# A change to a kernel

A Trainium2 kernel in raw Bass. Each change is traced through the code before it is run; then its result is given, and at the end why.

## The inputs

The reference program's inputs, by name, type and shape:

~~~text
L0_attn_x: float32 [4, 2048, 512]
L0_attn_W_kv_down: float32 [512, 128]
L0_attn_W_k_up: float32 [128, 512]
L0_attn_W_v_up: float32 [128, 512]
L0_attn_W_q: float32 [512, 512]
L0_attn_W_q_rope: float32 [512, 32]
L0_attn_W_k_rope: float32 [128, 32]
L0_attn_W_o: float32 [512, 512]
L0_ffn_W_r: float32 [512, 512]
L0_ffn_W_k: float32 [512, 512]
L0_ffn_W_v: float32 [512, 512]
L0_ffn_mu_r: float32 [512]
L0_ffn_mu_k: float32 [512]
L0_c: float32 [4, 512]
L0_wmod: float32 [512, 3072]
~~~

## The kernel

This version passes the check below. Parts that the changes do not touch are left out, as marked.

~~~python
from contextlib import ExitStack
import concourse.bass as bass
from concourse import mybir
F32 = mybir.dt.float32
F32R = mybir.dt.float32r
BF16 = mybir.dt.bfloat16
ALU = mybir.AluOpType
ACT = mybir.ActivationFunctionType
AX_X = mybir.AxisListType.X
P = 128
NB, T, D = 4, 2048, 512
NH, HD, DR = 16, 32, 32
DC = 128
CH = 512
NCH = NB * T // CH
TCH = T // CH
NC = D // P
TB = CH // P
GH = P // HD
NG = NH // GH
NU = NG * NB
SCALE = (HD + DR) ** -0.5
# ... lines 23 to 26 left out
def waits(eng, *pairs):
    pairs = [(sem, v if isinstance(v, int) else eng.snap(v)) for sem, v in pairs]
    for sem, v in pairs:
        eng.wait_ge(sem, v)
def wait_alone(eng, sem, value, mark):
    eng.wait_ge(sem, value)
    eng.sem_inc(mark, 1)
# ... lines 34 to 37 left out
def setup(nc, keep, dram, scratch, prj):
    with ExitStack() as ctx:
        sb = lambda n, s, d: ctx.enter_context(nc.sbuf_tensor("mod_" + n, s, d))
        sem = lambda n: ctx.enter_context(nc.semaphore("mod_" + n))
# ... lines 42 to 56 left out
        def _(sp):
# ... lines 58 to 64 left out
            sp.dma_start(scratch["gate"], gate[:]).then_inc(gate_stored, 16)
            sp.wait_ge(gate_stored, 16)
        @block.scalar
        def _(act):
# ... lines 69 to 71 left out
            for raw, (hi, lo) in prj["weights"]:
                act.copy(hi[:], raw[:]).then_inc(w_hi, 1)
# ... lines 74 to 88 left out
        def _(dve):
# ... lines 90 to 101 left out
            link(dve.reciprocal(e_t[:], e_t[:]))
            dve.tensor_tensor(s_t[:], c_t[:], e_t[:], ALU.mult).then_inc(s_ready, 1)
# ... lines 104 to 107 left out
            for i, plus in enumerate((0.0, 1.0, 0.0, 1.0)):
                for b in range(NB):
                    dve.tensor_scalar(keep["mod"][:, i, :, b * TCH:(b + 1) * TCH],
                                      ps_col[:, i, :, b:b + 1].broadcast_to([P, NC, TCH]), plus, None, ALU.add)
# ... lines 112 to 114 left out
            link(dve.scalar_tensor_tensor(out=gabs[:], in0=graw[:], scalar=-1.0, in1=graw[:], op0=ALU.mult, op1=ALU.max))
            link(dve.tensor_scalar(graw[:], graw[:], 0.0, 2.0, ALU.is_ge, ALU.mult))
            link(dve.tensor_scalar(graw[:], graw[:], -1.0, None, ALU.add))
            dve.scalar_tensor_tensor(out=gate[:], in0=gabs[:], scalar=0.25, in1=graw[:],
                                     op0=ALU.max, op1=ALU.mult).then_inc(gate_ready, 1)
# ... lines 120 to 156 left out
def projection_buffers(nc, ctx):
    sb = lambda n, s, d: ctx.enter_context(nc.sbuf_tensor("prj_" + n, s, d))
# ... lines 159 to 166 left out
def projection(nc, keep, dram, scratch, prj):
    with ExitStack() as ctx:
        sb = lambda n, s, d: ctx.enter_context(nc.sbuf_tensor("prj_" + n, s, d))
        sem = lambda n: ctx.enter_context(nc.semaphore("prj_" + n))
# ... lines 171 to 181 left out
        q, k = pair("q", [P, NG, CH]), pair("k", [P, NG, CH])
        v_sb = sb("v_sb", [P, NG, TB, P], F32)
# ... lines 184 to 208 left out
        sp_mark, dve_mark = sem("sp_mark"), sem("dve_mark")
        block = ctx.enter_context(nc.Block())
        @block.sync
        def _(sp):
# ... lines 213 to 215 left out
            to = {a: scratch[a].rearrange("(g n) p t -> n p g t", g=NG) for a in ("q_hi", "q_lo", "k_hi", "k_lo")}
            to_v = scratch["v"].rearrange("(g n) p m c -> n p g m c", g=NG)
            to_r = [[scratch[a].rearrange("(g n) p t -> n p g t", g=NG) for a in pr]
                    for pr in (("qr_hi", "kr_hi"), ("qr_lo", "kr_lo"))]
            def body(n, load_x, load_tab):
                if load_x:
                    wait_alone(sp, xn_ready, TB * (n + 1) + TB, sp_mark)
                    sp.dma_start(x_sb[:], x_v[n + 2]).then_inc(x_in, 16)
                wait_alone(sp, hi_ready, len(HI) * n + HI["q3"], sp_mark)
                sp.dma_start(to["q_hi"][n], as_f32(q[0][:])).then_inc(st_q, 16)
                wait_alone(sp, *was_taken("q3", n), sp_mark)
                wait_alone(sp, *was_taken("q2", n), sp_mark)
                wait_alone(sp, *was_taken("q1", n), sp_mark)
                wait_alone(sp, *was_taken("q0", n), sp_mark)
                sp.dma_start(to["q_lo"][n], as_f32(q[1][:])).then_inc(st_q, 16)
                wait_alone(sp, rot_hi, 2 * n + 2, sp_mark)
                if load_tab:
                    sp.dma_start(rot_tab[:], dram["rope"][n + 1]).then_inc(tab_in, 16)
                for j in range(2):
                    sp.dma_start(to_r[0][j][n], as_f32(rot[0][:, j, None, :]).broadcast_to([DR, NG, CH])).then_inc(st_r, 16)
                wait_alone(sp, rot_lo, 2 * n + 2, sp_mark)
                for j in range(2):
                    sp.dma_start(to_r[1][j][n], as_f32(rot[1][:, j, None, :]).broadcast_to([DR, NG, CH])).then_inc(st_r, 16)
                wait_alone(sp, hi_ready, len(HI) * n + HI["k3"], sp_mark)
                sp.dma_start(to["k_hi"][n], as_f32(k[0][:])).then_inc(st_k, 16)
                for g in ("k3", "k2", "k1", "k0"):
                    wait_alone(sp, *was_taken(g, n), sp_mark)
                sp.dma_start(to["k_lo"][n], as_f32(k[1][:])).then_inc(st_k, 16)
                for g in ("v0", "v1", "v2", "v3"):
                    wait_alone(sp, *was_taken(g, n), sp_mark)
# ... lines 246 to 253 left out
        def _(dve):
            for t in taken:
                dve.sem_inc(t, 1)
# ... lines 257 to 265 left out
            def normalise(n, reuse):
                dve.wait_ge(rstd_done, n + 1)
                if reuse:
                    dve.wait_ge(t_ready, NC * n)
                for m in range(TB):
                    dve.tensor_scalar(xn[:, m, :], x_sb[:, m, :], mv[:, m, 0:1], rstd[:, m:m + 1],
                                      ALU.subtract, ALU.mult).then_inc(xn_ready, 1)
            def modulate(n, reuse):
                for c in range(NC):
# ... lines 275 to 277 left out
                    dve.tensor_scalar(h_f[:, c, :], ps_t[:, c, :], keep["mod"][:, 1, c, bass.ds(n, 1)],
                                      keep["mod"][:, 0, c, bass.ds(n, 1)], ALU.mult, ALU.add).then_inc(hf_ready, 1)
            def rotate(g, j, n, reuse):
# ... lines 281 to 284 left out
                dve.tensor_tensor(rot_a[:, j, :], ps[0:DR, b, :], rot_tab[0:DR, :], ALU.mult).then_inc(rot_mul, 1)
                dve.tensor_tensor(rot_b[:, j, :], ps[DR:2 * DR, b, :], rot_tab[DR:2 * DR, :], ALU.mult).then_inc(taken[b], 1)
# ... lines 287 to 297 left out
            def body(n, nxt, reuse):
# ... lines 299 to 306 left out
                if nxt:
                    normalise(n + 1, True)
# ... lines 309 to 318 left out
            normalise(0, False)
# ... lines 320 to 325 left out
        def _(act):
            for s in (st_q, st_k, st_v, st_r):
                act.sem_inc(s, 1)
            def split_h(n, c, reuse):
# ... lines 330 to 332 left out
                act.copy(h[0][:, c, :], h_f[:, c, :]).then_inc(hhi_ready, 1)
            def high_part(g, dst, n, store, per):
# ... lines 335 to 337 left out
                act.copy(dst, ps[:, IDX[g] % 4, :]).then_inc(hi_ready, 1)
            def take_v(m, n):
# ... lines 340 to 342 left out
                act.copy(v_sb[:, :, m, :], ps[:, b, :].rearrange("p (g c) -> p g c", g=NG)).then_inc(taken[b], 1)
            def rotary_high(j, n):
                act.wait_ge(rot_sum, 2 * n + j + 1)
                act.wait_ge(st_r, 64 * n + 1)
                act.copy(rot[0][:, j, :], rot_f[:, j, :]).then_inc(rot_hi, 1)
# ... lines 348 to 441 left out
STEPS = [TB * (j + 1) for j in range(TCH)]
FIRST = [sum(STEPS[:j]) for j in range(TCH)]
NSTEP = sum(STEPS)
# ... lines 445 to 458 left out
def max_pieces(j):
    return [(j, hh, r, kc) for kc in range(j + 1) for hh in range(GH) for r in range(TB)]
def for_next(item):
    return item[0] < 2 or (item[0] == 2 and item[-1] == 0)
def room(s):
    if s == NSTEP:
        return CH // 2
    return step_width(s) * (2 if any(s - FIRST[j] in (2, 3) for j in range(1, TCH)) else 5) // 5
def max_schedule():
    plan = {s: [] for s in range(NSTEP + 1)}
# ... lines 469 to 471 left out
    for items, steps in ((own, range(1, 22)), (ahead, range(23, NSTEP + 1))):
# ... lines 473 to 478 left out
    for j in range(TCH):
        last = max(s for s in plan if pieces[j][-1] in plan[s])
        plan[min(last + 1, NSTEP)].append((j, "turn"))
    return plan
def attention(nc, keep, scratch):
    with ExitStack() as ctx:
        sb = lambda n, s, d: ctx.enter_context(nc.sbuf_tensor("att_" + n, s, d))
        sem = lambda n: ctx.enter_context(nc.semaphore("att_" + n))
        k_a = sb("k_a", [P, GH, T], F32R)
        k_b = sb("k_b", [2 * HD + 1, GH, T], F32R)
        q_a = [sb(f"q_a{j}", [P, GH, CH], F32R) for j in range(TCH)]
        q_b = [sb(f"q_b{j}", [2 * HD + 1, GH, CH], F32R) for j in range(TCH)]
        v = sb("v", [P, TCH, TB, P], F32)
        probs = [sb(f"probs{i}", [P, GH, CH], F32) for i in range(RING)]
        k_next = sb("k_next", [P, GH, CH], F32R)
        sum_g = sb("sum_g", [P, GH, CH], F32)
# ... lines 495 to 501 stand in the diff
        ps_m = ctx.enter_context(nc.psum_tensor("att_ps_m", [P, MBANKS, CH], F32))
        q_in = [sem(f"q_in{j}") for j in range(TCH)]
        k_in = [sem(f"k_in{j}") for j in range(TCH)]
        v_in = [sem(f"v_in{j}") for j in range(TCH)]
        m_in = [sem(f"m_in{j}") for j in range(TCH)]
        scores_ready = sem("scores_ready")
        probs_ready = sem("probs_ready")
        pv_done = sem("pv_done")
# ... lines 510 to 518 stand in the diff
        ones_ready = sem("ones_ready")
        cleared = sem("cleared")
        PLAN = max_schedule()
        ORDER = [item for s in range(NSTEP + 1) for item in PLAN[s]]
        AHEAD = (max_pieces(0) + [(0, "turn")] + max_pieces(1) + [it for it in max_pieces(2) if for_next(it)]
                 + [(1, "turn")])
        NPIECE = len(ORDER)
        assert NSTEP % RING == 0
        NAHEAD = len(AHEAD)
        SHARES = sum_shares()
        def heads_ready(u, s, hh):
            return GH * (NSTEP * u + s) + hh + 1 + SBANKS
        def future_cleared(u, j, i):
            return TB * (TCH * u + j) + i - TB * j + 1
        def summed(u, j, i):
            return len(SHARES) * (u + 1) + next(n for n, (jj, steps) in enumerate(SHARES) if jj == j and i in steps) + 1
        CLOSED = [j for j in range(TCH) if set(SHARE_OF[j]) != {"T"}]
        def denominators_ready(u, j):
            if j not in CLOSED:
                return pv_done, NSTEP * u + FIRST[j] + STEPS[j] + RING
            return den_ready, len(CLOSED) * u + CLOSED.index(j) + 2
        DEN_AT = {min(FIRST[j] + STEPS[j] + 1, NSTEP): j for j in range(TCH)}
# ... lines 541 to 547 left out
        sp_mark, pool_mark = sem("sp_mark"), sem("pool_mark")
        block = ctx.enter_context(nc.Block())
        @block.sync
        def _(sp):
            heads = {a: scratch[a].rearrange("n (h r) t -> n r h t", h=GH) for a in ("q_hi", "q_lo", "k_hi", "k_lo")}
            def rotary(a, i):
                return scratch[a][i][:, None, :].broadcast_to([DR, GH, CH])
            def load_q(u, j):
                i = TCH * u + j
                for row, src in ((0, heads["q_hi"][i]), (HD, rotary("qr_hi", i)),
                                 (2 * HD, heads["q_hi"][i]), (3 * HD, rotary("qr_hi", i))):
                    sp.dma_start(as_f32(q_a[j][row:row + HD, :, :]), src).then_inc(q_in[j], 16)
                for row, src in ((0, heads["q_lo"][i]), (HD, rotary("qr_lo", i))):
                    sp.dma_start(as_f32(q_b[j][row:row + HD, :, :]), src).then_inc(q_in[j], 16)
            def load_k(u, j):
                i = TCH * u + j
                for row, src in ((0, heads["k_hi"][i]), (HD, rotary("kr_hi", i)),
                                 (2 * HD, heads["k_lo"][i]), (3 * HD, rotary("kr_lo", i))):
                    sp.dma_start(as_f32(k_a[row:row + HD, :, j * CH:(j + 1) * CH]), src).then_inc(k_in[j], 16)
                for row, src in ((0, heads["k_hi"][i]), (HD, rotary("kr_hi", i))):
                    sp.dma_start(as_f32(k_b[row:row + HD, :, j * CH:(j + 1) * CH]), src).then_inc(k_in[j], 16)
            def load_k_next(u):
                i = TCH * u
                for row, src in ((0, heads["k_hi"][i]), (HD, rotary("kr_hi", i)),
                                 (2 * HD, heads["k_lo"][i]), (3 * HD, rotary("kr_lo", i))):
                    sp.dma_start(as_f32(k_next[row:row + HD, :, :]), src).then_inc(kn_in, 16)
            def load_v(u, j):
                sp.dma_start(v[:, j, :, :], scratch["v"][TCH * u + j]).then_inc(v_in[j], 16)
            def place_max(u, j):
                wait_alone(sp, piece_taken, turned(u, j), sp_mark)
# ... lines 578 to 585 stand in the diff
                for j in range(TCH - 1):
                    if j >= 1:
                        place_max(u, j + 1)
                    if nxt:
                        wait_alone(sp, scores_ready, GH * (NSTEP * u + FIRST[j] + STEPS[j]), sp_mark)
                        load_q(u + 1, j)
                    store_o(u, j)
                if nxt:
                    for j in range(TCH):
                        wait_alone(sp, scores_ready, GH * (NSTEP * u + FIRST[TCH - 1] + TB * (j + 1)), sp_mark)
                        load_k(u + 1, j)
                        wait_alone(sp, pv_done, NSTEP * u + FIRST[TCH - 1] + TB * (j + 1) + RING, sp_mark)
                        load_v(u + 1, j)
                        if j == 1:
                            place_max(u + 1, 0)
                    load_q(u + 1, TCH - 1)
                store_o(u, TCH - 1)
                if nxt:
                    place_max(u + 1, 1)
            load_k_next(0)
            for j in range(TCH):
                load_q(0, j)
                load_k(0, j)
                load_v(0, j)
            place_max(0, 0)
            place_max(0, 1)
# ... lines 612 to 618 stand in the diff
            act.sem_inc(o_copied, 1)
            def exponentials(u, j, i):
                s = FIRST[j] + i
                c0 = max(0, i - TB * j) * P
                old = (s - RING) % NSTEP
                for hh in range(GH):
                    act.wait_ge(scores_ready, GH * (NSTEP * u + s) + hh + 1)
                    if hh == 0:
                        need = [(pv_done, NSTEP * u + s + 1)]
                        if SHARE_OF[STEP_OF[old][0]][STEP_OF[old][1]] != "T":
                            need.append((sum_added, summed(u if s >= RING else u - 1, *STEP_OF[old])))
                        waits(act, *need)
                    act.activation(probs[s % RING][:, hh, c0:CH], ps_s[(GH * s + hh) % SBANKS][:, c0:CH], ACT.Exp,
# ... lines 632 to 639 stand in the diff
                        exponentials(u, j, i)
                        if i == 0 and j:
                            take_output(u, j - 1)
                take_output(u, TCH - 1)
            with act.Fori(0, NU) as u:
# ... lines 645 to 653 stand in the diff
                    dve.wait_ge(piece_ready, seq + 1)
                    if item[1] == "turn":
                        dve.tensor_scalar(neg_max[:, j, :], ps_m[0:GH * TB, bank, 0:P], -1.0, None,
                                          ALU.mult).then_inc(piece_taken, 1)
                        continue
                    _, hh, r, kc = item
                    width = CH if kc < j else (r + 1) * P
                    dve.tensor_reduce(piece_max[:, j, hh * TB + r, kc:kc + 1], ps_m[:, bank, 0:width], AX_X,
                                      ALU.max).then_inc(piece_taken, 1)
# ... lines 663 to 682 stand in the diff
                        part = items[len(items) * n // (len(extra) + 1):len(items) * (n + 1) // (len(extra) + 1)]
                        if s == NSTEP:
                            part = items if n == 0 else []
                        maxima(u, part, place)
                        place += len(part)
                        if n < len(extra):
                            extra[n]()
            maxima(0, AHEAD, 0)
            with dve.Fori(0, NU - 1) as u:
                body(u, True)
            body(NU - 1, False)
        @block.gpsimd
        def _(pool):
            pool.sem_inc(sum_added, len(SHARES))
            pool.sem_inc(den_ready, 1)
            pool.memset(as_f32(k_b[2 * HD:2 * HD + 1, :, :]), 1.0).then_inc(ones_ready, 1)
            shares = {(j, steps[-1]): steps for j, steps in SHARES}
            def clear_future(u, j, i):
                at = probs[(FIRST[j] + i) % RING][:, :, (i - TB * j) * P:(i - TB * j + 1) * P]
                pool.affine_select(out=at, in_=at, compare_op=ALU.is_ge, fill=0.0, base=0, pattern=[[0, GH], [1, P]],
                                   channel_multiplier=-1).then_inc(cleared, 1)
            def body(u):
                for j in range(TCH):
                    for i in range(STEPS[j]):
# ... lines 707 to 710 left out
                        if i < TB * j and steps:
                            pool.wait_ge(probs_ready, heads_ready(u, s, GH - 1))
                        if i >= TB * j:
                            wait_alone(pool, probs_ready, heads_ready(u, s, GH - 1), pool_mark)
# ... lines 715 to 723 left out
            with pool.Fori(0, NU) as u:
                body(u)
        @block.tensor
        def _(pe):
            mm = pe.matmul
            pe.sem_inc(pv_done, RING)
            def loads(u):
                return 6 * 16 * (u + 1)
            def maximum(unit, item, place, u):
# ... lines 733 to 738 left out
                if item[1] == "turn":
                    pe.wait_ge(max_ready, TCH * u + j + 1)
                    pe.transpose(ps_m[0:GH * TB, bank, 0:P], row_max[:, j, :], keep["ident_f"][:]).then_inc(piece_ready, 1)
# ... lines 742 to 756 left out
            def scores(u, j, i, hh):
                s = FIRST[j] + i
                at, bank = GH * s + hh, (GH * s + hh) % SBANKS
                c0 = max(0, i - TB * j) * P
                used = at - SBANKS if at >= SBANKS else max(k for k in range(GH * NSTEP) if k % SBANKS == bank) - GH * NSTEP
                need = [(probs_ready, GH * NSTEP * u + used + 1 + SBANKS)]
                if i == 0 and hh == 0:
                    need.append((m_in[j], 16 * u + 16))
                if i == TB * j and hh == 0:
                    need.append((k_in[j], loads(u)))
                waits(pe, *need)
# ... lines 768 to 771 left out
            def over_keys(out, stat, mov, start, stop, c0=0):
                for hh in range(GH):
                    last = mm(out[hh * HD:(hh + 1) * HD, c0:CH], stat(hh), mov[:, hh, c0:CH],
                              start=start, stop=stop, skip_group_check=True)
                return last
            ones = lambda hh: keep["ones32"][:]
            def weighted_values(u, j, i):
                s = FIRST[j] + i
                c0 = max(0, i - TB * j) * P
                if i >= TB * j:
                    pe.wait_ge(cleared, future_cleared(u, j, i))
                else:
                    pe.wait_ge(probs_ready, heads_ready(u, s, GH - 1))
                if i == 0:
                    pe.wait_ge(o_copied, TCH * u + j + 1)
                if i == TB * j:
                    pe.wait_ge(v_in[j], 16 * u + 16)
                last = over_keys(ps_o, lambda hh: v[:, i // TB, i % TB, hh * HD:(hh + 1) * HD], probs[s % RING],
                                 start=(i == 0), stop=(i == STEPS[j] - 1), c0=c0)
# ... lines 791 to 803 stand in the diff
            def body(u, nxt):
                place = NAHEAD
                before = None
                for s in range(NSTEP + 1):
                    j, i = STEP_OF[s] if s < NSTEP else (TCH, 0)
                    parts = [lambda hh=hh: scores(u, j, i, hh) for hh in range(GH) if s < NSTEP]
                    if before:
                        parts.append(lambda: weighted_values(u, *before))
                    items = kept_items(s, nxt)
                    if s == NSTEP:
                        parts = [lambda: None] * (len(items) - 1) + parts
                    for n, part in enumerate(parts):
                        part()
                        for it in items[len(items) * n // len(parts):len(items) * (n + 1) // len(parts)]:
                            maximum(u, it, place, u + 1 if for_next(it) else u)
                            place += 1
                    if DEN_AT.get(s) in CLOSED:
                        close_denominators(u, DEN_AT[s])
                    before = (j, i)
            for place, item in enumerate(AHEAD):
                maximum(0, item, place, 0)
            pe.wait_ge(ones_ready, 1)
            with pe.Fori(0, NU - 1) as u:
                body(u, True)
            body(NU - 1, False)
def feedforward(nc, keep, dram, scratch, out):
    with ExitStack() as ctx:
        sb = lambda n, s, d: ctx.enter_context(nc.sbuf_tensor("ffn_" + n, s, d))
        sem = lambda n: ctx.enter_context(nc.semaphore("ffn_" + n))
        pair = lambda n, s: (sb(n + "_hi", s, F32R), sb(n + "_lo", s, F32R))
        w_o, w_r, w_k, w_v = (pair(n, [P, NC, D]) for n in ("w_o", "w_r", "w_k", "w_v"))
# ... lines 835 to 840 stand in the diff
        x1_kept = sb("x1_kept", [P, TB, D], F32)
        stats = sb("stats", [P, TB, 6], F32)
        mv = sb("mv", [P, TB, 2], F32)
        veps = sb("veps", [P, TB], F32)
        rstd = sb("rstd", [P, TB], F32)
        h2 = sb("h2", [P, NC, 1 + CH], F32)
        diff = sb("diff", [P, NC, CH], F32)
        mix_f = sb("mix_f", [P, 2, 2, CH], F32)
        mix_r, mix_k = pair("mix_r", [P, NC, CH]), pair("mix_k", [P, NC, CH])
        gate_r = sb("gate_r", [P, TB, D], F32)
        relu = sb("relu", [P, 2, CH], F32)
        act_f = sb("act_f", [P, 2, CH], F32)
# ... lines 853 to 864 stand in the diff
        bn_done, mv_done, veps_done, rstd_done = sem("bn_done"), sem("mv_done"), sem("veps_done"), sem("rstd_done")
        xn_ready, t_ready, h2_ready, carry_ready = sem("xn_ready"), sem("t_ready"), sem("h2_ready"), sem("carry_ready")
        diff_ready = sem("diff_ready")
        mix_ready, mix_hi, mix_lo = ([sem(f"{a}_{g}") for g in "rk"] for a in ("mix_ready", "mix_hi", "mix_lo"))
        gate_ready, actf_ready, act_hi, act_lo = (sem(n) for n in ("gate_ready", "actf_ready", "act_hi", "act_lo"))
        y_ready = sem("y_ready")
        GRP = [f"{a}{i}" for a in "rokv" for i in range(4)]
        IDX = {g: i for i, g in enumerate(GRP)}
        def skipped(g, n):
            return 1 if isinstance(n, int) and n == NCH - 1 and g[0] in "kv" else 0
        def ready(g, n):
            return grp_ready, 16 * n + IDX[g] + 5 - 4 * skipped(g, n)
        def bank_free(g, n):
            return taken[IDX[g] % 4], 4 * n + IDX[g] // 4 + 1 - skipped(g, n)
        def was_taken(g, n):
            return taken[IDX[g] % 4], 4 * n + IDX[g] // 4 + 2 - skipped(g, n)
        def o_ready(m, n):
            return (grp_ready, m + 1) if isinstance(n, int) and n == 0 else ready(f"o{m}", n - 1)
        def o_taken(m, n):
            return (taken[m], 1) if isinstance(n, int) and n == 0 else was_taken(f"o{m}", n - 1)
        dve_mark, pool_mark, sp_mark = sem("dve_mark"), sem("pool_mark"), sem("sp_mark")
        block = ctx.enter_context(nc.Block())
        @block.sync
        def _(sp):
# ... lines 889 to 898 stand in the diff
            sp.dma_start(x_sb[:], x_v[0]).then_inc(x_in, 16)
            sp.dma_start(gate[:], scratch["gate"][None].broadcast_to([P, NB, 2, D])).then_inc(gate_in, 16)
# ... lines 901 to 916 stand in the diff
                body(n, True)
            body(NCH - 2, False)
            body(NCH - 1, False)
            sp.wait_ge(y_stored, 16 * NCH + 1)
        @block.vector
        def _(dve):
            dve.sem_inc(x1_copied, 1)
            dve.sem_inc(y_ready, 1)
            dve.memset(h2[:], 0.0).then_inc(carry_ready, 1)
            def weight_low(i):
                w = (w_o, w_r, w_k, w_v)[i]
                dve.wait_ge(w_hi, i + 1)
                dve.tensor_tensor(w[1][:], ps_t[:] if i else w_raw[0][:], as_f32(w[0][:]), ALU.subtract).then_inc(w_lo, 1)
            def attention_out(n):
                b = n // TCH
                dve.wait_ge(x1_copied, TB * n + 1)
                for m in range(TB):
                    dve.wait_ge(*o_ready(m, n))
                    dve.tensor_tensor(x1[:, m, :], ps[:, m, :], gate[:, bass.ds(b, 1), 0, :].rearrange("p o d -> p (o d)"),
                                      ALU.mult).then_inc(taken[m], 1)
# ... lines 937 to 945 left out
            def normalise(n):
                dve.wait_ge(rstd_done, n + 1)
                for m in range(TB):
                    dve.tensor_scalar(xn[:, m, :], x1[:, m, :], mv[:, m, 0:1], rstd[:, m:m + 1],
                                      ALU.subtract, ALU.mult).then_inc(xn_ready, 1)
            def carry(n, reuse):
# ... lines 952 to 954 left out
                dve.tensor_scalar(h2[:, :, 0:1], h2[:, :, CH:CH + 1], keep["carry_flag"][:, bass.ds(n, 1)], None,
                                  ALU.mult).then_inc(carry_ready, 1)
                dve.wait_ge(carry_ready, n + 2)
            def modulate(n, c):
                dve.wait_ge(t_ready, NC * n + c + 1)
                dve.tensor_scalar(h2[:, c, 1:1 + CH], ps_t[:, c, :], keep["mod"][:, 3, c, bass.ds(n, 1)],
                                  keep["mod"][:, 2, c, bass.ds(n, 1)], ALU.mult, ALU.add).then_inc(h2_ready, 1)
# ... lines 962 to 966 left out
            def mix(n, c, j):
# ... lines 968 to 971 left out
                dve.scalar_tensor_tensor(out=mix_f[:, c % 2, j, :], in0=diff[:, c, :], scalar=mu[:, j, c:c + 1],
                                         in1=h2[:, c, 0:CH], op0=ALU.mult, op1=ALU.add).then_inc(mix_ready[j], 1)
            def mix_low(n, c, j):
                dst = (mix_r, mix_k)[j]
                dve.wait_ge(mix_hi[j], NC * n + c + 1)
                dve.tensor_tensor(dst[1][:, c, :], mix_f[:, c % 2, j, :], as_f32(dst[0][:, c, :]),
# ... lines 978 to 1000 left out
                dve.tensor_scalar(relu[:, m % 2, :], ps[:, m, :], 0.0, None, ALU.max).then_inc(taken[m], 1)
            def value_out(n, m):
                dve.wait_ge(*ready(f"v{m}", n))
                dve.wait_ge(gate_ready, TB * n + m + 1)
                dve.tensor_tensor(gate_r[:, m, :], ps[:, m, :], gate_r[:, m, :], ALU.mult).then_inc(taken[m], 1)
            def body(n, nxt):
                if nxt:
                    attention_out(n + 1)
                    layernorm(n + 1)
                for m in range(NC):
                    key_relu(n, m)
                    if m == 1 and nxt:
                        normalise(n + 1)
                if nxt:
                    carry(n + 1, True)
                    token_shift(n + 1, lambda m: value_out(n, m))
# ... lines 1017 to 1022 stand in the diff
            dve.wait_ge(gate_in, 16)
            attention_out(0)
            layernorm(0)
            weight_low(3)
# ... lines 1027 to 1032 stand in the diff
            body(NCH - 1, False)
        @block.scalar
# ... lines 1035 to 1042 stand in the diff
                for c in range(NC):
                    act.wait_ge(mix_ready[j], NC * n + c + 1)
                    act.copy(dst[0][:, c, :], mix_f[:, c % 2, j, :]).then_inc(mix_hi[j], 1)
            def keep_x1(n):
                act.wait_ge(y_stored, 16 * n + 1)
                for m in range(TB):
                    act.wait_ge(x1_ready, TB * n + m + 1)
                    act.copy(x1_kept[:, m, :], x1[:, m, :]).then_inc(x1_copied, 1)
            def key_high(n, m):
                act.wait_ge(actf_ready, NC * n + m + 1)
                act.copy(kact[0][:, m, :], act_f[:, m % 2, :]).then_inc(act_hi, 1)
            def body(n, nxt, after):
                for m in range(TB):
                    act.wait_ge(*ready(f"r{m}", n))
                    act.wait_ge(y_ready, TB * n + 1)
                    act.activation(gate_r[:, m, :], ps[:, m, :], ACT.Sigmoid).then_inc(taken[m], 1)
                keep_x1(n)
# ... lines 1060 to 1065 left out
                if nxt:
                    mix_high(n + 1, 0)
                    if after:
                        act.wait_ge(*ready("v3", n))
                        split_attention(n + 2)
                    mix_high(n + 1, 1)
            act.wait_ge(w_in[0], 16)
            act.copy(w_o[0][:], w_raw[0][:]).then_inc(w_hi, 1)
            split_attention(0)
            for i, w in enumerate((w_r, w_k, w_v)):
                act.wait_ge(w_turned, NC * (i + 1))
                act.copy(w[0][:], ps_t[:]).then_inc(w_hi, 1)
            mix_high(0, 0)
            act.wait_ge(grp_ready, 4)
            split_attention(1)
            mix_high(0, 1)
            with act.Fori(0, NCH - 2) as n:
                body(n, True, True)
            body(NCH - 2, True, False)
# ... lines 1085 to 1090 stand in the diff
                    pool.tensor_tensor(att[1][:, g, :], att_f[:, g, :], as_f32(att[0][:, g, :]), ALU.subtract).then_inc(att_lo, 1)
            def residual(n):
                for m in range(TB):
                    pool.wait_ge(x_in, 16 * n + 16)
                    pool.wait_ge(*o_taken(m, n))
                    pool.tensor_tensor(x1[:, m, :], x1[:, m, :], x_sb[:, m, :], ALU.add).then_inc(x1_ready, 1)
            def inv_std(n):
                pool.wait_ge(veps_done, n + 1)
                pool.tensor_tensor(rstd[:], veps[:], keep["minus_half"][:], ALU.pow).then_inc(rstd_done, 1)
            def body(n, nxt, after):
                b = n // TCH
                for m in range(TB):
                    wait_alone(pool, *was_taken(f"r{m}", n), pool_mark)
                    pool.tensor_tensor(gate_r[:, m, :], gate_r[:, m, :],
                                       gate[:, bass.ds(b, 1), 1, :].rearrange("p o d -> p (o d)"), ALU.mult).then_inc(gate_ready, 1)
                if nxt:
                    residual(n + 1)
                    inv_std(n + 1)
# ... lines 1109 to 1124 stand in the diff
            body(NCH - 2, True, False)
            body(NCH - 1, False, False)
        @block.tensor
        def _(pe):
            mm = pe.matmul
            def token_rows(g, act_pair, w, m, n, low_ready):
                pe.wait_ge(*bank_free(g, n))
                for c in range(NC):
                    if m == 0:
                        pe.wait_ge(low_ready, NC * n + c + 1)
                    last = three_pass(mm, ps[:, m, :], [a[:, c, m * P:(m + 1) * P] for a in act_pair],
                                      [a[:, c, :] for a in w], first=(c == 0), last=(c == NC - 1))
                last.then_inc(grp_ready, 1)
            def attention_out(n, reuse):
                pe.wait_ge(att_lo, NG * n + NG)
                for m in range(TB):
                    if reuse:
                        pe.wait_ge(*bank_free(f"o{m}", n - 1))
                    for c in range(NG):
                        last = three_pass(mm, ps[:, m, :], [a[:, c, m * P:(m + 1) * P] for a in att],
                                          [a[:, c, :] for a in w_o], first=(c == 0), last=(c == NG - 1))
# ... lines 1146 to 1183 left out
            pe.wait_ge(w_lo, 4)
            transposes(0, False)
            with pe.Fori(0, NCH - 1) as n:
                body(n, True)
            body(NCH - 1, False)
def rope_table():
    import numpy as np
    inv_freq = (np.float32(1.0) / np.float32(10000.0) ** (np.arange(0, DR, 2, dtype=np.float32) / np.float32(DR))).astype(np.float32)
    angle = np.outer(np.arange(T, dtype=np.float32), inv_freq).astype(np.float32).T
    cos, sin = np.cos(angle), np.sin(angle)
    rows = np.concatenate([cos, cos, -sin, sin], axis=0).astype(np.float32)
    chunks = rows.reshape(2 * DR, TCH, CH).transpose(1, 0, 2)
    return np.ascontiguousarray(np.tile(chunks, (NB, 1, 1)))
def adaln_block(nc, dram, out):
    def scratch_of(name, shape):
        return nc.dram_tensor(name, shape, F32, kind="Internal").ap()
# ... lines 1200 to 1205 stand in the diff
    with ExitStack() as ctx:
        sb = lambda n, s, d: ctx.enter_context(nc.sbuf_tensor(n, s, d))
        keep = {
            "ident_f": sb("ident_f", [P, P], F32), "ident_b": sb("ident_b", [P, P], BF16),
            "mask_kq": sb("mask_kq", [P, P], BF16), "mask_qk": sb("mask_qk", [P, P], BF16),
            "ones32": sb("ones32", [P, HD], F32), "minus_half": sb("minus_half", [P, TB], F32),
            "carry_flag": sb("carry_flag", [P, NCH], F32),
            "mod": sb("mod", [P, 4, NC, NCH], F32),
        }
        with ExitStack() as first:
            prj = projection_buffers(nc, first)
            setup(nc, keep, dram, scratch, prj)
            projection(nc, keep, dram, scratch, prj)
        attention(nc, keep, scratch)
        feedforward(nc, keep, dram, scratch, out)
_INS = {
# ... lines 1222 to 1244 left out
~~~

## The check

Each version is built for the chip and then run in the instruction-level simulator with its race detector on. The run must end, and the outputs must be finite and agree with the reference within bounds. A version can fail by a data race, a semaphore race, a deadlock, NaN or inf, wrong values, a read of memory that it has not written, or a refusal by the build. The simulator fills memory that was never written with NaN and refuses most reads of bytes that still belong to an earlier tile. The race detector takes semaphore waits and drains, with what follows from them, as order. Queue order serves between TensorE's matmuls and transposes, except in the row-tile case below; on another engine it does not order a compute instruction's write after an earlier compute instruction's read, whatever the distance. It also counts as data races, when nothing orders them, two engines on one PSUM bank and 32-partition quadrant, reads included; two matmuls from different row tiles of one tiling mode into one bank and quadrant; and two Pool instructions in which different Q7 cores both read or both write the same 16 partitions, the cores being counted from each operand's start partition. A wait on an engine's compute instruction covers its earlier compute instructions. Most reads of SBUF or PSUM bytes last written under another tensor's name are refused, padding included.

## Change 1, to the kernel above

~~~diff
--- before.py
+++ after.py
@@ -495,7 +495,7 @@
         piece_max = sb("piece_max", [P, TCH, GH * TB, TCH], F32)
         row_max = sb("row_max", [P, TCH, GH * TB], F32)
         neg_max = sb("neg_max", [GH * TB, TCH, P], F32R)
-        o_raw, rden, o_sb = (sb(n, [P, CH], F32) for n in ("o_raw", "rden", "o_sb"))
+        o_sb, den_sb = ([sb(f"{n}{i}", [P, CH], F32) for i in range(2)] for n in ("o_sb", "den_sb"))
         ps_s = [ctx.enter_context(nc.psum_tensor(f"att_ps_s{i}", [P, CH], F32)) for i in range(SBANKS)]
         ps_o = ctx.enter_context(nc.psum_tensor("att_ps_o", [P, CH], F32))
         ps_d = ctx.enter_context(nc.psum_tensor("att_ps_d", [P, CH], F32))
@@ -510,9 +510,8 @@
         sum_added = sem("sum_added")
         o_copied = sem("o_copied")
         den_ready = sem("den_ready")
-        rden_ready = sem("rden_ready")
+        den_copied, den_stored = sem("den_copied"), sem("den_stored")
         kn_in = sem("kn_in")
-        o_ready = sem("o_ready")
         o_stored = sem("o_stored")
         piece_ready, piece_taken = sem("piece_ready"), sem("piece_taken")
         max_ready = sem("max_ready")
@@ -578,8 +577,10 @@
                 sp.dma_start(as_f32(q_b[j][2 * HD:2 * HD + 1, :, :]).rearrange("o h (r t) -> o (h r) t", t=P),
                              as_f32(neg_max[:, j, :])).then_inc(m_in[j], 16)
             def store_o(u, j):
-                wait_alone(sp, o_ready, TCH * u + j + 2, sp_mark)
-                sp.dma_start(scratch["o"][TCH * u + j], o_sb[:]).then_inc(o_stored, 16)
+                wait_alone(sp, o_copied, TCH * u + j + 2, sp_mark)
+                sp.dma_start(scratch["o"][TCH * u + j], o_sb[j % 2][:]).then_inc(o_stored, 16)
+                wait_alone(sp, den_copied, TCH * u + j + 2, sp_mark)
+                sp.dma_start(scratch["den"][TCH * u + j], den_sb[j % 2][0:P:HD, :]).then_inc(den_stored, 16)
             def body(u, nxt):
                 if nxt:
                     load_k_next(u + 1)
@@ -612,7 +613,8 @@
             with sp.Fori(0, NU - 1) as u:
                 body(u, True)
             body(NU - 1, False)
-            sp.wait_ge(o_stored, 16 * NU * TCH + 1)
+            sp.wait_ge(o_stored, 16 * (NU * TCH + 2))
+            sp.wait_ge(den_stored, 16 * (NU * TCH + 2))
         @block.scalar
         def _(act):
             act.sem_inc(probs_ready, SBANKS)
@@ -632,8 +634,8 @@
                                    scale=SCALE).then_inc(probs_ready, 1)
             def take_output(u, j):
                 act.wait_ge(pv_done, NSTEP * u + FIRST[j] + STEPS[j] + RING)
-                act.wait_ge(o_ready, TCH * u + j + 1)
-                act.copy(o_raw[:], ps_o[:]).then_inc(o_copied, 1)
+                act.wait_ge(o_stored, 16 * (TCH * u + j + 1))
+                act.copy(o_sb[j % 2][:], ps_o[:]).then_inc(o_copied, 1)
             def body(u):
                 for j in range(TCH):
                     for i in range(STEPS[j]):
@@ -645,9 +647,9 @@
                 body(u)
         @block.vector
         def _(dve):
-            dve.sem_inc(o_ready, 1)
-            dve.sem_inc(o_stored, 1)
-            dve.sem_inc(rden_ready, TB)
+            dve.sem_inc(o_stored, 32)
+            dve.sem_inc(den_stored, 32)
+            dve.sem_inc(den_copied, 1)
             def maxima(u, items, place):
                 for n, item in enumerate(items):
                     j, seq, bank = item[0], NPIECE * u + place + n, (place + n) % MBANKS
@@ -663,20 +665,14 @@
                     if item == max_pieces(j)[-1]:
                         dve.wait_ge(piece_taken, seq + 1)
                         dve.tensor_reduce(row_max[:, j, :], piece_max[:, j, :, 0:j + 1], AX_X, ALU.max).then_inc(max_ready, 1)
-            def invert(u, j, r):
-                if r == 0:
-                    waits(dve, denominators_ready(u, j), (o_ready, TCH * u + j + 1))
-                dve.reciprocal(rden[:, r * P:(r + 1) * P], ps_d[:, r * P:(r + 1) * P]).then_inc(rden_ready, 1)
-            def normalise(u, j):
-                waits(dve, (rden_ready, TB * (TCH * u + j + 2)), (o_copied, TCH * u + j + 2), (o_stored, 16 * (TCH * u + j) + 1))
-                dve.tensor_tensor(o_sb[:], o_raw[:], rden[:], ALU.mult).then_inc(o_ready, 1)
+            def take_denominators(u, j):
+                waits(dve, denominators_ready(u, j), (den_stored, 16 * (TCH * u + j + 1)))
+                dve.tensor_copy(den_sb[j % 2][:], ps_d[:]).then_inc(den_copied, 1)
             def body(u, nxt):
                 place = NAHEAD
                 extras = {s: [] for s in range(NSTEP + 1)}
                 for s, j in DEN_AT.items():
-                    for r in range(TB):
-                        extras[min(s + 1 + r // 2, NSTEP)].append(lambda j=j, r=r: invert(u, j, r))
-                    extras[min(s + 2, NSTEP)].append(lambda j=j: normalise(u, j))
+                    extras[min(s + 1, NSTEP)].append(lambda j=j: take_denominators(u, j))
                 for s in range(NSTEP + 1):
                     items, extra = kept_items(s, nxt), extras[s]
                     for n in range(len(extra) + 1):
@@ -791,13 +787,13 @@
                 if SHARE_OF[j][i] == "T":
                     first = i == SHARE_OF[j].index("T")
                     if first:
-                        pe.wait_ge(rden_ready, TB * (TCH * u + j + 1))
+                        pe.wait_ge(den_copied, TCH * u + j + 1)
                     last = over_keys(ps_d, ones, probs[s % RING], start=first,
                                      stop=(j not in CLOSED and i == STEPS[j] - 1), c0=c0)
                 last.then_inc(pv_done, 1)
             def close_denominators(u, j):
                 if "T" not in SHARE_OF[j]:
-                    pe.wait_ge(rden_ready, TB * (TCH * u + j + 1))
+                    pe.wait_ge(den_copied, TCH * u + j + 1)
                 pe.wait_ge(sum_added, summed(u, j, SHARE_OF[j].rindex("G")))
                 last = over_keys(ps_d, ones, sum_g, start=("T" not in SHARE_OF[j]), stop=True)
                 last.then_inc(den_ready, 1)
@@ -835,6 +831,7 @@
         mu = sb("mu", [P, 2, NC], F32)
         gate = sb("gate", [P, NB, 2, D], F32)
         att_f = sb("att_f", [P, NG, CH], F32)
+        att_r = sb("att_r", [P, NG // 2, CH], F32)
         att = pair("att", [P, NG, CH])
         x_sb = sb("x_sb", [P, TB, D], F32)
         x1 = sb("x1", [P, TB, D], F32)
@@ -853,12 +850,14 @@
         ps_t = ctx.enter_context(nc.psum_tensor("ffn_ps_t2", [P, NC, CH], F32))
         ps = ctx.enter_context(nc.psum_tensor("ffn_ps_ffn", [P, 4, CH], F32))
         xn = diff
+        den = mix_f[:, 0, :, :].rearrange("p j t -> p (j t)")
         w_raw = (diff, x1, x1_kept, gate_r)
         kact = att
         w_in = [sem(f"w_in_{a}") for a in "orkv"]
         w_turned, w_hi, w_lo, mu_in, gate_in = (sem(n) for n in ("w_turned", "w_hi", "w_lo", "mu_in", "gate_in"))
         att_in, x_in, y_stored = sem("att_in"), sem("x_in"), sem("y_stored")
         att_hi, att_lo = sem("att_hi"), sem("att_lo")
+        den_in, rden_ready, rden_stored, att_r_in, att_scaled = (sem(n) for n in ("den_in", "rden_ready", "rden_stored", "att_r_in", "att_scaled"))
         grp_ready = sem("grp_ready")
         taken = [sem(f"taken{s}") for s in range(4)]
         x1_ready, x1_copied = sem("x1_ready"), sem("x1_copied")
@@ -889,10 +888,17 @@
             x_v = dram["x"].rearrange("b (t m p) d -> (b t) p m d", m=TB, p=P)
             y_v = out.rearrange("b (t m p) d -> (b t) p m d", m=TB, p=P)
             att_v = scratch["o"].rearrange("(g n) p t -> n p g t", g=NG)
+            rden_v = scratch["rden"].rearrange("(g n) h t -> n h g t", g=NG)
+            flat = {a: scratch[a].rearrange("s (k h) t -> (s k) (h t)", k=2) for a in ("den", "rden")}
+            def load_reciprocals(n, half):
+                for h in range(GH):
+                    sp.dma_start(att_r[h * HD:(h + 1) * HD, :, :],
+                                 rden_v[n][h][None, 2 * half:2 * half + 2, :].broadcast_to([HD, 2, CH])).then_inc(att_r_in, 16)
             def load_weight(i):
                 name = ("w_o", "w_r", "w_k", "w_v")[i]
                 sp.dma_start(w_raw[i][:], dram[name].rearrange("(c p) n -> p c n", p=P)).then_inc(w_in[i], 16)
             load_weight(1)
+            sp.dma_start(den[:], flat["den"]).then_inc(den_in, 16)
             load_weight(0)
             sp.dma_start(att_f[:], att_v[0]).then_inc(att_in, 16)
             load_weight(2)
@@ -901,16 +907,28 @@
             load_weight(3)
             sp.dma_start(mu[:, 0, :], dram["mu_r"].rearrange("(c p) -> p c", p=P), allow_slow_non_contiguous=True).then_inc(mu_in, 16)
             sp.dma_start(mu[:, 1, :], dram["mu_k"].rearrange("(c p) -> p c", p=P), allow_slow_non_contiguous=True).then_inc(mu_in, 16)
+            sp.wait_ge(rden_ready, 1)
+            sp.dma_start(flat["rden"], den[:]).then_inc(rden_stored, 16)
+            sp.wait_ge(rden_stored, 16)
+            load_reciprocals(0, 0)
+            sp.wait_ge(att_scaled, 2)
+            load_reciprocals(0, 1)
             sp.wait_ge(att_lo, NG)
             sp.dma_start(att_f[:], att_v[1]).then_inc(att_in, 16)
+            load_reciprocals(1, 0)
+            sp.wait_ge(att_scaled, NG + 2)
+            load_reciprocals(1, 1)
             sp.wait_ge(x1_ready, TB)
             sp.dma_start(x_sb[:], x_v[1]).then_inc(x_in, 16)
             def body(n, ahead):
                 if ahead:
                     wait_alone(sp, att_lo, NG * (n + 2), sp_mark)
                     sp.dma_start(att_f[:], att_v[n + 2]).then_inc(att_in, 16)
+                    load_reciprocals(n + 2, 0)
                     wait_alone(sp, x1_ready, TB * (n + 2), sp_mark)
                     sp.dma_start(x_sb[:], x_v[n + 2]).then_inc(x_in, 16)
+                    wait_alone(sp, att_scaled, NG * (n + 2) + 2, sp_mark)
+                    load_reciprocals(n + 2, 1)
                 wait_alone(sp, y_ready, TB * n + TB + 1, sp_mark)
                 sp.dma_start(y_v[n], x1_kept[:]).then_inc(y_stored, 16)
             with sp.Fori(0, NCH - 2) as n:
@@ -1017,6 +1035,8 @@
                 else:
                     for m in range(TB):
                         value_out(n, m)
+            dve.wait_ge(den_in, 16)
+            dve.reciprocal(den[:], den[:]).then_inc(rden_ready, 1)
             weight_low(0)
             weight_low(1)
             weight_low(2)
@@ -1027,6 +1047,7 @@
             normalise(0)
             carry(0, False)
             dve.wait_ge(mu_in, 32)
+            dve.wait_ge(rden_stored, 16)
             token_shift(0, lambda m: None)
             with dve.Fori(0, NCH - 1) as n:
                 body(n, True)
@@ -1035,8 +1056,8 @@
         def _(act):
             act.sem_inc(y_stored, 1)
             def split_attention(n):
-                act.wait_ge(att_in, 16 * n + 16)
                 for g in range(NG):
+                    act.wait_ge(att_scaled, NG * n + g + 1)
                     act.copy(att[0][:, g, :], att_f[:, g, :]).then_inc(att_hi, 1)
             def mix_high(n, j):
                 dst = (mix_r, mix_k)[j]
@@ -1085,6 +1106,12 @@
             body(NCH - 1, False, False)
         @block.gpsimd
         def _(pool):
+            def scale_attention(n, half):
+                pool.wait_ge(att_in, 16 * n + 16)
+                pool.wait_ge(att_r_in, 16 * GH * (2 * n + half + 1))
+                for g in range(2):
+                    att_g = att_f[:, 2 * half + g, :]
+                    pool.tensor_tensor(att_g, att_g, att_r[:, g, :], ALU.mult).then_inc(att_scaled, 1)
             def low_attention(n):
                 for g in range(NG):
                     pool.wait_ge(att_hi, NG * n + g + 1)
@@ -1109,16 +1136,23 @@
                 for m in range(NC):
                     pool.wait_ge(act_hi, NC * n + m + 1)
                     pool.tensor_tensor(kact[1][:, m, :], act_f[:, m % 2, :], as_f32(kact[0][:, m, :]), ALU.subtract).then_inc(act_lo, 1)
+                if after:
+                    scale_attention(n + 2, 0)
                 for m in range(TB):
                     pool.wait_ge(*was_taken(f"v{m}", n))
                     pool.wait_ge(x1_copied, TB * n + m + 2)
                     pool.tensor_tensor(x1_kept[:, m, :], x1_kept[:, m, :], gate_r[:, m, :], ALU.add).then_inc(y_ready, 1)
                 if after:
+                    scale_attention(n + 2, 1)
                     low_attention(n + 2)
+            scale_attention(0, 0)
+            scale_attention(0, 1)
             pool.wait_ge(gate_in, 16)
             low_attention(0)
             residual(0)
             inv_std(0)
+            scale_attention(1, 0)
+            scale_attention(1, 1)
             low_attention(1)
             with pool.Fori(0, NCH - 2) as n:
                 body(n, True, True)
@@ -1200,6 +1234,7 @@
     slots = NG * NCH
     scratch = {a: scratch_of("s_" + a, (slots, P, CH)) for a in ("q_hi", "q_lo", "k_hi", "k_lo", "o")}
     scratch["v"] = scratch_of("s_v", (slots, P, TB, P))
+    scratch["den"], scratch["rden"] = (scratch_of("s_" + a, (slots, GH, CH)) for a in ("den", "rden"))
     scratch["gate"] = scratch_of("s_gate", (NB, 2, D))
     for a in ("qr_hi", "qr_lo", "kr_hi", "kr_lo"):
         scratch[a] = scratch_of("s_" + a, (slots, DR, CH))
~~~

### Trace

1. The hunks, in order.
 - SBUF: `o_raw, rden, o_sb` (three [P, CH] F32) become `o_sb0/1` and `den_sb0/1`, four of 2 KiB per partition.
 - Semaphores: `rden_ready` and `o_ready` go. `den_copied` and `den_stored` come.
 - `store_o`: now two DMAs, from `o_sb[j % 2]` on `o_stored` and from `den_sb[j % 2][0:P:HD, :]` on `den_stored`. The end of SP waits for 16*(NU*TCH+2) on both.
 - `take_output`: waits on `o_stored`, copies `ps_o` to `o_sb[j % 2]`.
 - DVE: initial increments 32, 32 and 1. `invert` and `normalise` become `take_denominators`, which copies `ps_d`.
 - PE: the `rden_ready` waits become `den_copied`.
 - Feed-forward: new `att_r`, alias `den` on `mix_f[:, 0]`, five semaphores, SP loads, a DVE reciprocal, Pool `scale_attention`, and `split_attention` waiting on `att_scaled`.
 - DRAM: `scratch["den"]` and `scratch["rden"]`, each (slots, GH, CH).

2. Constants. NB*T/CH = 16 = NCH, TCH = 4, NG = 4, NU = 16, GH = 4, STEPS = 4, 8, 12, 16, NSTEP = 40, slots = 64. Let idx = TCH*u + j.

3. Space in attention. In KiB: `k_a` 32, `k_b` 32, `q_a` 32, `q_b` 32, `v` 8, `k_next` 8, `sum_g` 8, new outputs 8, which is 160. `probs` is 8*RING. The definition of RING is left out; the growth is 2 KiB. With RING = 5 the total is 200, plus about 3.3 for the maxima and 2.5 for `keep`: about 205.7, under the roughly 208 that the Trainium skill's SBUF page gives. RING = 8 would not have fitted before either.

4. Space in feed-forward. Bytes: weights 65536, `gate` 16384, `att_f` 8192, `att_r` 4096, `att` 16384, `x_sb`, `x1`, `x1_kept` 24576, `h2` 8208, `diff` 8192, `mix_f` 8192, mix pairs 32768, `gate_r` 8192, `relu` and `act_f` 8192, small ones 192 (`mu` 32, `stats` 96, `mv` 32, `veps` and `rstd` 32). That is 209104. `keep` adds 512+768+128+16+64+1024 = 2512, giving 211616 against about 212,800. It fits by about 1,200 bytes, small-tensor rounding apart.

5. `ps_d`. Can PE restart the sum while DVE reads it? PE waits `den_copied >= TCH*u + j + 1`. The initial value is 1 and each `take_denominators` adds 1, so idx 1 waits for 2, the copy of idx 0. The other way, DVE waits `denominators_ready(u, j)`. The bank is handed over correctly, also through `close_denominators`. `tensor_copy` from PSUM in fp32 is legal on VectorE.

6. `ps_o`. PE's `pe.wait_ge(o_copied, TCH*u + j + 1)` is unchanged; ScalarE's copy still increments `o_copied` after `pv_done`. Closed.

7. `o_sb` reuse. The copy for idx overwrites the buffer of idx-2 (TCH is even, so j % 2 equals idx % 2). The wait is `act.wait_ge(o_stored, 16 * (TCH * u + j + 1))`, with 32 from DVE at the start.
 - idx 0: 16, met by the initial 32.
 - idx 1: 32, met by the initial 32. No store need have landed.
 - idx 2: 48, the initial 32 plus 16. Store 0 is meant to supply the 16.
 - middle, idx 30: 496 = 32 + 16*29, meant to be stores 0 to 28.
 - last, idx 63: 1024 = 32 + 16*62, meant to be stores 0 to 61.
 As a count it is right if stores land in order.

8. Can store 1 supply any of those 16 at idx 2? SP issues store 0 after `o_copied >= 2` and store 1 after `o_copied >= 3`. The third count is ScalarE's copy of idx 1, whose own `o_stored` wait of 32 is met by the initial increment. So that wait does not require store 0 to have landed.

9. Does another wait on SP lie between stores 0 and 1 that implies store 0 has landed? SP runs: store 0, `den_copied >= 2`, den store 0, `place_max(u, 2)` on `piece_taken`, a `scores_ready` wait, `load_q(u+1, 1)`, then `o_copied >= 3`. None depends on `o_stored`. Via DVE, `take_denominators` for idx 1 waits `den_stored >= 32`, again the initial value. The left-out lines of `body` on PE carry no store semaphore in what is printed. No wait on a store semaphore therefore keeps store 1 behind store 0.

10. Does the queue order them? The Trainium skill's DMA page says completion is not FIFO per issuing engine, and that two DMAs in flight on one semaphore let a wait pass before the earlier has fully landed; it asks for one semaphore per in-flight slot. Thus `o_stored >= 48`, taken as a count, does not say by itself which store supplied the 16. The pattern repeats at any idx from 2 on. The old wait, `16 * (TCH*u + j) + 1`, required every earlier store before the next result was made.

11. `den_stored` has the same shape. `take_denominators` for idx 2 waits 48; DVE's copy for idx 1 waits only 32, so no wait on `den_stored` orders den store 1 behind den store 0. The final SP waits, 16*66 = 1056 = 32 + 16*64, need every increment and are unambiguous.

12. Is the initial `sem_inc` ambiguous itself? Value 16 or 32 cannot be reached before the 32 arrives, because store 0 follows the copy that waits for 16. That part closes.

13. Shared semaphores elsewhere: `q_in` waits for all six loads, `st_r` for all of a chunk's. New `att_r_in` waits 64*(2n + half + 1), which is all four DMAs of each load, and the next load starts only after `att_scaled` or `att_lo`. No ambiguity there.

14. `den` alias. `flat["den"]` is 64*2 = 128 rows of 2*512 = 1024; `mix_f[:, 0]` flattens to [128, 1024]. DMA writes it, DVE waits `den_in`, and SP stores after `rden_ready`. `dve.wait_ge(rden_stored, 16)` stands before `token_shift(0)` rewrites `mix_f`. The name is the same tensor. Closed.

15. Feed-forward order for chunk n+2. SP loads `att_f` after `att_lo >= NG*(n+2)`, so chunk n+1 is finished. Pool scales half 0 at `att_r_in` 64*(2n+5), and SP loads half 1 at `att_scaled >= NG*(n+2)+2`, issued before SP waits on `y_ready`. Pool reaches half 1 after its y additions. ScalarE waits per group. No cycle appears. `att_r` is not overwritten before both groups are read.

16. `den_sb[j % 2][0:P:HD, :]` takes partitions 0, 32, 64, 96 through dim 0, four rows of 512, matching (GH, CH). The partition step lies in dim 0, where the DMA page puts it. The rows were written by the full copy.

17. Weighing. The counts, aliases and space close. The output staging does not: moving to two buffers leaves two stores on one counting semaphore while waits ask for a partial total. No wait on a store semaphore orders store idx-2's increment against store idx-1's, and that holds on every schedule. The first wait that shows it is ScalarE's `o_stored >= 48` at u = 0, j = 2, with `den_stored` beside it. The forecast is a semaphore race.

Verdict before the run: it fails with a semaphore race (chance of passing: 13 in 100).

### Result

The version failed with a semaphore race.

~~~text
SemaphoreRace: DVE (I-3275) waits for semaphore $170 att_den_stored >= 48, which can be met by SP (I-1445) (incremented it to 48) and also by SP (I-1492) (incremented it to 64): on hardware the wait may pass after either.
~~~

## Trying a fix

Step 11 found it: DVE's wait for `att_den_stored` at 48 is `take_denominators` for idx 2, and SP's increments to 48 and 64 are den stores 0 and 1. Steps 8 to 10 show the same counts for `o_stored`. Each output buffer needs its own semaphore.

~~~diff
--- before.py
+++ after.py
@@ -511,7 +511,7 @@
         o_copied = sem("o_copied")
         den_ready = sem("den_ready")
-        den_copied, den_stored = sem("den_copied"), sem("den_stored")
+        den_copied, den_stored = sem("den_copied"), [sem(f"den_stored{i}") for i in range(2)]
         kn_in = sem("kn_in")
-        o_stored = sem("o_stored")
+        o_stored = [sem(f"o_stored{i}") for i in range(2)]
         piece_ready, piece_taken = sem("piece_ready"), sem("piece_taken")
         max_ready = sem("max_ready")
@@ -579,7 +579,7 @@
             def store_o(u, j):
                 wait_alone(sp, o_copied, TCH * u + j + 2, sp_mark)
-                sp.dma_start(scratch["o"][TCH * u + j], o_sb[j % 2][:]).then_inc(o_stored, 16)
+                sp.dma_start(scratch["o"][TCH * u + j], o_sb[j % 2][:]).then_inc(o_stored[j % 2], 16)
                 wait_alone(sp, den_copied, TCH * u + j + 2, sp_mark)
-                sp.dma_start(scratch["den"][TCH * u + j], den_sb[j % 2][0:P:HD, :]).then_inc(den_stored, 16)
+                sp.dma_start(scratch["den"][TCH * u + j], den_sb[j % 2][0:P:HD, :]).then_inc(den_stored[j % 2], 16)
             def body(u, nxt):
                 if nxt:
@@ -614,6 +614,6 @@
                 body(u, True)
             body(NU - 1, False)
-            sp.wait_ge(o_stored, 16 * (NU * TCH + 2))
-            sp.wait_ge(den_stored, 16 * (NU * TCH + 2))
+            for s in (*o_stored, *den_stored):
+                sp.wait_ge(s, 16 * (NU * TCH // 2 + 1))
         @block.scalar
         def _(act):
@@ -635,5 +635,5 @@
             def take_output(u, j):
                 act.wait_ge(pv_done, NSTEP * u + FIRST[j] + STEPS[j] + RING)
-                act.wait_ge(o_stored, 16 * (TCH * u + j + 1))
+                act.wait_ge(o_stored[j % 2], 16 * (TCH // 2 * u + j // 2 + 1))
                 act.copy(o_sb[j % 2][:], ps_o[:]).then_inc(o_copied, 1)
             def body(u):
@@ -648,6 +648,6 @@
         @block.vector
         def _(dve):
-            dve.sem_inc(o_stored, 32)
-            dve.sem_inc(den_stored, 32)
+            for s in (*o_stored, *den_stored):
+                dve.sem_inc(s, 16)
             dve.sem_inc(den_copied, 1)
             def maxima(u, items, place):
@@ -667,5 +667,5 @@
                         dve.tensor_reduce(row_max[:, j, :], piece_max[:, j, :, 0:j + 1], AX_X, ALU.max).then_inc(max_ready, 1)
             def take_denominators(u, j):
-                waits(dve, denominators_ready(u, j), (den_stored, 16 * (TCH * u + j + 1)))
+                waits(dve, denominators_ready(u, j), (den_stored[j % 2], 16 * (TCH // 2 * u + j // 2 + 1)))
                 dve.tensor_copy(den_sb[j % 2][:], ps_d[:]).then_inc(den_copied, 1)
             def body(u, nxt):
~~~

With 16 at the start, idx 2 waits for 32 on semaphore 0, which only store 0 can supply; store 2 follows the copy behind that wait. The final waits are 16*33 = 528, or 16 + 16*32, on each of four semaphores. Two more semaphores and no SBUF are used. The remaining risk is a fault in the feed-forward part that the first one hid; its printed counts and order of waits show none. Chance of passing: 83 in 100.

The patched version passed the check.

The run confirms the cause: with one semaphore per output buffer the race is gone and nothing hidden behind it showed. It was not run on a chip. The patch cures the fault and keeps both buffers, with two stores of one kind still allowed to be open. It gives up only two more semaphores. The `o_stored` half was never reported by the check and was not run apart, so it is not proven alone. Issuing each store only after the store before it of the same kind has landed would also give the missing order, with one store of a kind open at a time; that is not run.

## Why change 1 failed

The Trainium skill's DMA page states the deciding rule: completion is not FIFO per issuing engine, so two DMAs in flight on one semaphore let a wait pass early; it asks for one semaphore per in-flight slot.

The passing kernel's `(o_stored, 16 * (TCH * u + j) + 1)` required every earlier store.

The trace in hindsight. Step 11 decided it: den stores 0 and 1 raise one semaphore and, to the check, nothing orders the second's increment behind the first's, so a partial total does not say which landed.

Step 17 is false in "The first wait that shows it is ScalarE's `o_stored >= 48`": the check reported DVE's wait, on `att_den_stored`. The `o_stored` twin has the same printed counts, and the patched version splits it too.

Step 3 guessed RING = 5 with its definition left out; step 13's `q_in` wait is likewise left out. The recounted sums hold: about 1,200 bytes spare in step 4, and 496, 1024 and 1056 in steps 7 and 11. The patched version, which keeps these buffers, settles the space doubts.

To carry over. When a single staging buffer becomes two and its stores keep one DMA semaphore, check whether the next store can be issued before the awaited one has landed; if so, a partial total does not identify the store. Either give each buffer its own semaphore, or order the next store after the awaited one has landed.
